# A change to a kernel

A Trainium2 kernel in raw Bass. Each change is traced through the code before it is run; then its result is given, and at the end why.

## The inputs

From the reference program:

~~~python
kernel_name = 'mk_sandwich_d2_jaxref_r8_f634f7'
~~~

The reference program's inputs, by name, type and shape:

~~~text
L0_attn_x: float32 [2, 512, 256]
L0_attn_rms_w: float32 [256]
L0_attn_wq: float32 [256, 256]
L0_attn_bq: float32 [256]
L0_attn_wk: float32 [256, 256]
L0_attn_bk: float32 [256]
L0_attn_wv: float32 [256, 256]
L0_attn_bv: float32 [256]
L0_attn_wo: float32 [256, 256]
L0_attn_bo: float32 [256]
L0_ffn_router_w: float32 [8, 256]
L0_ffn_down_w: float32 [8, 16, 256]
L0_ffn_up_w: float32 [8, 256, 16]
L1_attn_wq: float32 [256, 256]
L1_attn_wk: float32 [256, 256]
L1_attn_wv: float32 [256, 256]
L1_attn_wo: float32 [256, 256]
L1_attn_lq1: float32 [32]
L1_attn_lk1: float32 [32]
L1_attn_lq2: float32 [32]
L1_attn_lk2: float32 [32]
L1_ffn_router_w: float32 [256, 64]
L1_ffn_router_bias: float32 [64]
L1_ffn_wg: float32 [64, 256, 64]
L1_ffn_wu: float32 [64, 256, 64]
L1_ffn_wd: float32 [64, 64, 256]
L1_ffn_swg: float32 [2, 256, 256]
L1_ffn_swu: float32 [2, 256, 256]
L1_ffn_swd: float32 [2, 256, 256]
~~~

## The kernel

This version passes the check below. Parts that the changes do not touch are left out, as marked.

~~~python
from contextlib import ExitStack
import numpy as np
import concourse.bass as bass
from concourse import mybir
P = 128
B, S, D = 2, 512, 256
TOK = B * S
NT = TOK // P
TB = S // P
KT = D // P
HEADS0, HD0 = 16, 16
ROT = HD0 // 2
# ... lines 13 to 16 left out
E1, F1, TOPK1 = 64, 64, 4
# ... lines 18 to 21 left out
NEG = -1.0e30
# ... lines 23 to 67 left out
PAIRS = E1 // 2
NTILE = -(-(TOK * TOPK1 + PAIRS * (P - 1)) // P // 8) * 8
U = 8
LAG_GU, LAG_TA, LAG_D = 1, 3, 5
NBODY = NTILE // U
# ... lines 73 to 97 left out
def build(nc, x, rms_w, wqkv0, bqkv0, wo0, bo0, wrd0, up0, wqkv1, wo1, lvec, router1, rbias1, wgu1, wd1,
          wsgu, wsd, rope, ident_in, mask_in, before_in, out, h_dram, y_dram):
    f32, f32r, bf16, f16 = mybir.dt.float32, mybir.dt.float32r, mybir.dt.bfloat16, mybir.dt.float16
    u32, i32 = mybir.dt.uint32, mybir.dt.int32
    ALU, ACT, AX = mybir.AluOpType, mybir.ActivationFunctionType, mybir.AxisListType
    ctx = ExitStack()
    with ctx:
        def sb(name, shape, dt=f32):
            return ctx.enter_context(nc.sbuf_tensor(name, shape, dt))
        def at(name, offset, shape, dt):
            return nc.alloc_sbuf_tensor_at(name, shape, dt, offset=offset)
        def sem(name):
            return ctx.enter_context(nc.semaphore(name))
        X = sb("X", [P, NT, D])
# ... lines 112 to 135 left out
        ident = sb("ident", [P, P])
# ... lines 137 to 139 left out
        bqkv_sb = sb("bqkv_sb", [P, 3 * D])
# ... lines 141 to 175 left out
        AT = kf[:, 4 * P:8 * P].rearrange("p (r c) -> p r c", r=4)
        SG = RB[:, :].rearrange("p (r c) -> p r c", r=4)
        vf = VA[:, :, :, :].rearrange("p t h c -> p (t h c)")
        halfv = NT * TOPK1 * E1 // 2
        OHB = [vf[:, 2 * b * halfv:(2 * b + 1) * halfv].rearrange("p (t k e) -> p t k e", t=TB, k=TOPK1)
               for b in range(B)]
        PRDB = [vf[:, (2 * b + 1) * halfv:(2 * b + 2) * halfv].rearrange("p (t k e) -> p t k e", t=TB, k=TOPK1)
                for b in range(B)]
        NC = NT * TOPK1
        LO1 = [vf[:, (2 * b + 1) * halfv:(2 * b + 2) * halfv].bitcast(f16).rearrange("p (n c) -> p n c", n=NC // 2)
               for b in range(B)]
        HI1 = wq_sb[:, :, :].rearrange("p k c -> p (k c)").bitcast(f16).rearrange(
            "p (n c) -> p n c", n=NC)
        XGR = [XG[:, r, :] for r in range(U)] + [vf[:, r * D:(r + 1) * D] for r in range(RING - U)]
        wqf = wq_sb[:, :, :].rearrange("p k c -> p (k c)")
        CG = [wqf[:, r * D:(r + 1) * D] for r in range(6)] + [wo_sb[:, r, :] for r in range(KT)] + \
             [XGR[(NTILE - RING + r) % RING] for r in range(RING)]
        WSGU = q0[:, U * D:U * D + 8 * D].rearrange("p (n c) -> p n c", n=NSB)
        WSD = QK[:, :, :].rearrange("p a c -> p (a c)").rearrange("p (n c) -> p n c", n=NSB)
        SACT = [[OT[:, 2 * n + h, :] if n < 2 else
                 XN[:, 4 * h + 2 * (n - 2):4 * h + 2 * (n - 1), :].rearrange("p a c -> p (a c)") for h in range(B)]
                for n in range(NSB)]
        UPART = {u: H[:, 2 * (u - AT_ONCE):2 * (u - AT_ONCE) + 2, :].rearrange("p t c -> p (t c)") if u < 2 * NSB - 1 else RA[:, :]
                 for u in range(AT_ONCE, 2 * NSB)}
        MKF = kf[:, 4 * P:8 * P].rearrange("p (t e) -> p t e", e=E1)
        MK = sb("MK", [P, NT, E1], bf16)
        before = sb("before", [P, P], bf16)
        onesb = sb("onesb", [P, P], bf16)
        ones64 = sb("ones64", [P, E1])
        iota16 = sb("iota16", [P, P], f16)
        iotaf = RA[:, P:2 * P]
        tokid = sb("tokid", [P, NT])
        tile_no = sb("tile_no", [P, 1])
        count2, slots2, upto, past, step2 = (bqkv_sb[:, PAIRS * a:PAIRS * (a + 1)] for a in range(5))
# ... lines 210 to 216 stand in the diff
        tok_of = sb("tok_of", [P, NTILE], u32)
        ecol = sb("ecol", [P, 4])
        ediag = sb("ediag", [P, P], bf16)
        spare = bqkv_sb[:, 7 * PAIRS:7 * PAIRS + NTILE]
        next_slot = sb("next_slot", [P, 1])
        spread = sb("spread", [P, 1])
        odd = sb("odd", [P, 2, NTILE])
        tmax = sb("tmax", [P, TOPK1])
        unread = sb("unread", [1, TOPK1])
        tlast = sb("tlast", [TOPK1, 1])
        TABS = sb("TABS", [TOPK1, 1], i32)
        nmean = sb("nmean", [P, NT])
        nb = sb("nb", [P, NT])
        TABG = sb("TABG", [1, NTILE + 2 * U], i32)
        TABW = sb("TABW", [1, NTILE + 2 * U], i32)
        PSUM = ctx.enter_context(nc.psum_tensor("PSUM", [P, 8, 512], f32))
        def bank(n, k=1):
            return PSUM[:, n:n + k, :].rearrange("p a c -> p (a c)")
        s_ld = sem("s_ld")
        s_x0 = sem("s_x0")
        s_x = sem("s_x")
        s_id = sem("s_id")
        s_wc = sem("s_wc")
        s_w0 = sem("s_w0")
        s_w1 = sem("s_w1")
        s_w1o = sem("s_w1o")
        s_dv = sem("s_dv")
        s_ac = sem("s_ac")
        s_fill = sem("s_fill")
        s_pool = sem("s_pool")
        s_const = sem("s_const")
        s_mask = sem("s_mask")
        s_mk = sem("s_mk")
        s_var = sem("s_var")
# ... lines 251 to 266 left out
        s_mps = sem("s_mps")
        s_mrd = sem("s_mrd")
        s_neg = sem("s_neg")
        s_rqps = sem("s_rqps")
        s_rq = sem("s_rq")
        s_sc = sem("s_sc")
        s_p = sem("s_p")
        s_pv = sem("s_pv")
        s_pve = sem("s_pve")
        s_na = sem("s_na")
        s_otps = sem("s_otps")
        s_on = sem("s_on")
        s_ontps = sem("s_ontps")
        s_ont = sem("s_ont")
        s_wo = sem("s_wo")
        s_woe = sem("s_woe")
        s_qkve1 = sem("s_qkve1")
        s_ve = sem("s_ve")
        s_tevk = sem("s_tevk")
        s_woe1 = sem("s_woe1")
        s_rd = sem("s_rd")
        s_lmax = sem("s_lmax")
        s_ex = sem("s_ex")
        s_sig = sem("s_sig")
        s_aw = sem("s_aw")
        s_awps = sem("s_awps")
        s_awt = sem("s_awt")
        s_up = sem("s_up")
        s_upe = sem("s_upe")
        s_lamd = sem("s_lamd")
        s_lame = sem("s_lame")
        s_rt = sem("s_rt")
        s_rte = sem("s_rte")
        s_rex = sem("s_rex")
        s_oh = sem("s_oh")
# ... lines 302 to 308 stand in the diff
        s_wgu = sem("s_wgu")
        s_wd = sem("s_wd")
        s_ws = sem("s_ws")
        s_gu = sem("s_gu")
        s_sg = sem("s_sg")
        s_gt = sem("s_gt")
        s_gx = [sem(f"s_gx{r}") for r in range(RING)]
        s_tx = sem("s_tx")
        s_xe = sem("s_xe")
        s_gup = sem("s_gup")
        s_sgs = sem("s_sgs")
        s_a = sem("s_a")
        s_ta = sem("s_ta")
        s_ate = sem("s_ate")
        s_d = sem("s_d")
        s_ye = sem("s_ye")
        s_st = [sem(f"s_st{r}") for r in range(4)]
        s_yg = [sem(f"s_yg{c}") for c in range(NT)]
        s_sd = sem("s_sd")
        s_zero = sem("s_zero")
        s_zeroed = sem("s_zeroed")
        s_wk = sem("s_wk")
        s_tmax = sem("s_tmax")
        s_tmps = sem("s_tmps")
        s_last = sem("s_last")
        s_hn = sem("s_hn")
        s_mx = sem("s_mx")
        s_tvar = sem("s_tvar")
        s_trstd = sem("s_trstd")
        s_tfin = sem("s_tfin")
        s_tfin2 = sem("s_tfin2")
        s_out = sem("s_out")
        block = ctx.enter_context(nc.Block())
        def slot(l, m):
            if l == 0:
# ... lines 344 to 366 left out
        def high_parts(sc, did, settle, qp, kp, rq, rk, d):
            did(sc.activation(qp[:, :, 0:d].bitcast(f32r), rq, ACT.Copy))
            did(sc.activation(kp[:, :, 0:d].bitcast(f32r), rk, ACT.Copy))
            did(sc.activation(qp[:, :, d:2 * d].bitcast(f32r), rq, ACT.Copy))
            did(sc.activation(kp[:, :, 2 * d:3 * d].bitcast(f32r), rk, ACT.Copy), s_hi)
        def high_parts1(sc, did, qp, kp, rq, rk, d):
            did(sc.activation(qp[:, :, 0:d].bitcast(f32r), rq, ACT.Copy))
            did(sc.activation(kp[:, :, 0:d].bitcast(f32r), rk, ACT.Copy), s_hi)
# ... lines 375 to 377 left out
        def low_parts(pool, qp, kp, rq, rk, d):
            pool.tensor_tensor(qp[:, :, 2 * d:3 * d], rq, qp[:, :, 0:d], ALU.subtract)
            pool.tensor_tensor(kp[:, :, d:2 * d], rk, kp[:, :, 0:d], ALU.subtract).then_inc(s_pad, 1)
# ... lines 381 to 405 left out
        def _(sp):
            sp.dma_start(X[:, 0:TB, :], x[0:S, :].rearrange("(t p) d -> p t d", p=P)).then_inc(s_x0, 16)
            sp.dma_start(ident[:, :], ident_in).then_inc(s_id, 16)
            sp.dma_start(X[:, TB:NT, :], x[S:TOK, :].rearrange("(t p) d -> p t d", p=P)).then_inc(s_x, 16)
# ... lines 410 to 424 left out
            sp.dma_start(y_dram.rearrange("(n p) d -> p n d", p=P),
                         PR[:, 1, 0, 0:D].unsqueeze(1).broadcast_to([P, NTILE, D])).then_inc(s_zeroed, 16)
# ... lines 427 to 436 left out
            for n in range(4):
                e = slice(8 * n, 8 * (n + 1))
# ... lines 439 to 452 left out
            for r in range(4):
                sp.wait_ge(s_st[r], 16 * NTILE // 4)
            for c in range(NT):
# ... lines 456 to 459 left out
                sp.dma_start(out[c * P:(c + 1) * P, :], X[:, c, :]).then_inc(s_out, 16)
            sp.wait_ge(s_out, 16 * NT)
        @block.gpsimd
        def _(pool):
# ... lines 464 to 475 left out
            pool.iota(tokid[:, :], [[P, NT]], base=-TOK, channel_multiplier=1,
# ... lines 477 to 479 left out
            pool.iota(next_slot[:, :], [[1, 1]], base=1, channel_multiplier=P,
# ... lines 481 to 486 left out
            def keep_past(l, b, step):
                at = 2 * l + b
                q, chunk, half = at_step(step)
                tiles = PR[:, (NCH * (QUADS * at + q) + chunk) % PSLOTS, 2 * half:2 * half + 2, :]
# ... lines 491 to 514 left out
            for i in range(NTILE):
# ... lines 516 to 523 left out
            for j in range(NC):
                k, c = TOPK1 - 1 - j // NT, j % NT
                if c == 0:
                    _, stored = nc.values_load_multi_w_load_instructions(
                        TABS[k:k + 1, 0:1], engines=[mybir.EngineType.Pool], min_val=16, max_val=16 * NTILE // 4)
# ... lines 529 to 531 left out
                if j >= OWN:
                    pool.wait_ge(s_tx, NTILE - RING + j - OWN + 1)
                n = c * TOPK1 + k
# ... lines 535 to 537 left out
            for c in range(NT - 2):
                pool.wait_ge(s_hn, c + 1)
                pool.tensor_tensor(X[:, c, :], X[:, c, :], H[:, c, :], ALU.add).then_inc(s_tfin, 1)
        @block.tensor
        def _(pe):
            def turn_tokens(k, b, first):
                pe.wait_ge(s_xn, turn_no(k, b))
                for kt in range(KT):
                    for i in range(TB):
                        mm = pe.transpose(bank(first + kt)[:, i * P:(i + 1) * P],
                                          XN[:, b * TB + i, kt * P:(kt + 1) * P], ident[:, :])
# ... lines 549 to 558 left out
            def turn_padded0(b, i, again):
                c = b * TB + i
                pe.wait_ge(s_pad, c + 1)
                for n, (q, g0) in enumerate(tunits(0)):
# ... lines 563 to 568 left out
                    for g in range(4):
                        mm = pe.transpose(turn_bank(c, n)[:, g * P:(g + 1) * P], src[:, g * P:(g + 1) * P], ident[:, :])
# ... lines 571 to 576 left out
            def turn_again(b, i, o, no):
                pe.wait_ge(s_neg, b * TB + no + 1)
                for g in range(4):
                    mm = pe.transpose(o[:, g * P:(g + 1) * P], QP0[:, b, i, g * P:(g + 1) * P], ident[:, :])
                mm.then_inc(s_rqps, 1)
            def weigh(l, b, q, chunk):
# ... lines 583 to 587 left out
                for j in CHUNKS[chunk]:
                    for ones in range(1 + l):
                        for k in range(4):
                            m = map_of(l, 4 * q + k)
                            if ones:
# ... lines 593 to 601 left out
            def scores(l, b, step):
# ... lines 603 to 605 left out
                q, chunk, half = at_step(step)
                for j in CHUNKS[chunk]:
                    for k in (2 * half, 2 * half + 1):
# ... lines 609 to 633 left out
            def after0(b, step):
                for r in range(TB // 2):
                    tiles, at, n = (2 * r, 2 * r + 1), OUT0 + 3 * r, b * TB // 2 + r
                    if step == at:
# ... lines 638 to 642 left out
                        for t in range(2):
                            for g in range(4):
                                mm = pe.transpose(bank(6 + t)[:, g * P:(g + 1) * P],
                                                  OT[:, g, tiles[t] * P:(tiles[t] + 1) * P], ident[:, :])
                        mm.then_inc(s_otps, 1)
                    if step == at + 1:
                        pe.wait_ge(s_on, n + 1)
                        for kt in range(KT):
                            for t in range(2):
                                mm = pe.transpose(bank(6)[:, (2 * kt + t) * P:(2 * kt + t + 1) * P],
                                                  XN[:, b * TB + tiles[t], kt * P:(kt + 1) * P], ident[:, :])
# ... lines 654 to 674 left out
                if step == GATED:
                    pe.wait_ge(s_aw, b + 1)
                    for i in range(TB):
                        mm = pe.transpose(bank(6)[:, i * P:(i + 1) * P], RB[:, i * P:(i + 1) * P], ident[:, :])
# ... lines 679 to 701 left out
                if 0 <= i < TB:
# ... lines 703 to 705 left out
                    for n, (q, g0) in enumerate(tunits(1)):
# ... lines 707 to 712 left out
                        for g in range(4):
                            mm = pe.transpose(bank(n)[:, g * P:(g + 1) * P],
                                              QKP1[:, c % 2, q, (g0 + g) * P:(g0 + g + 1) * P], ident[:, :])
# ... lines 716 to 794 left out
                        pe.wait_ge(s_mrd, 2 * (n - 1))
                    for m in (2 * n, 2 * n + 1):
                        maxima(0, *MUNITS[m], bank(m % 4))
            pe.wait_ge(s_tev, 2 * NT)
            pe.wait_ge(s_qkve, NT)
            pe.wait_ge(s_const, 2)
            pe.wait_ge(s_w0, 64)
            pe.wait_ge(s_ld, 64)
            pe.wait_ge(s_rq, TB)
            pe.wait_ge(s_mrd, len(MUNITS))
            attend(0, 0, max_beside, MAX_STEPS)
            pe.wait_ge(s_rq, 2 * TB)
            attend(0, 1, lambda step: after0(0, step), AFTER0)
            pe.wait_ge(s_tev, 2 * NT + 2 * TB)
            pe.wait_ge(s_tevk, 2 * TB)
            pe.wait_ge(s_ve, TB)
            attend(1, 0, lambda step: after0(1, step), AFTER0)
            pe.wait_ge(s_tev, 2 * NT + 2 * NT)
            pe.wait_ge(s_tevk, 2 * NT)
            pe.wait_ge(s_ve, NT)
            attend(1, 1, lambda step: after1(0, step), AFTER1)
            for step in range(AFTER1):
                after1(1, step)
            shared_up(4, (0,))
            pe.wait_ge(s_oh, B)
            pe.wait_ge(s_gt, AT_ONCE)
            for c in range(NT):
                o = bank(4)[:, c * E1:(c + 1) * E1]
                pe.matmul(o, before[:, :], MK[:, c, :], start=True, stop=(c == 0))
                for c2 in range(c):
                    pe.matmul(o, onesb[:, :], MK[:, c2, :], start=False, stop=(c2 == c - 1))
            for c in range(NT):
                mm = pe.matmul(bank(7)[:, 0:E1], onesb[:, :], MK[:, c, :], start=(c == 0), stop=(c == NT - 1))
            mm.then_inc(s_rank, 1)
            shared_up(4, (1,))
# ... lines 830 to 842 stand in the diff
            def columns(tab, top, i):
                _, v = nc.values_load_multi_w_load_instructions(
                    tab[0:1, i:i + 4], engines=[mybir.EngineType.PE], min_val=0, max_val=top,
                    skip_runtime_bounds_check_because="the pair is at most 31")
                return v
            ups, downs = {}, {}
            def fetch_up(i):
                if i < NTILE + LAG_GU:
                    ups[i // 4] = columns(TABG, (PAIRS - 1) * KT * 2 * P, i)
            def fetch_down(i):
                if i < NTILE + LAG_D:
                    downs[i // 4] = columns(TABW, (PAIRS - 1) * D, i)
            def step(i):
                if i < NTILE:
                    pe.wait_ge(s_gx[i % RING], 16 * (i // RING + 1))
                    if i >= 2:
                        pe.wait_ge(s_xe, i - 1)
                    for kt in range(KT):
                        mm = pe.transpose(bank(i % 2)[:, kt * P:(kt + 1) * P], XGR[i % RING][:, kt * P:(kt + 1) * P], ident[:, :])
                    mm.then_inc(s_tx, 1)
                if i % 4 == 1:
                    fetch_down(i + 3)
                if 0 <= i - LAG_D:
                    t, r = i - LAG_D, (i - LAG_D) % 4
                    pe.wait_ge(s_ate, t + 1)
                    if t >= 2:
                        pe.wait_ge(s_ye, t - 1)
                    pe.matmul(bank(6 + r % 2)[:, 0:D], AT[:, r, :], WD[:, bass.ds(downs[i // 4][i % 4], D)],
                              start=True, stop=True).then_inc(s_d, 1)
                if i % 4 == 2:
                    fetch_up(i + 2)
                if 0 <= i - LAG_GU < NTILE:
                    t, r = i - LAG_GU, (i - LAG_GU) % 4
                    pe.wait_ge(s_xe, t + 1)
# ... lines 877 to 882 left out
                if 0 <= i - LAG_TA < NTILE:
# ... lines 884 to 887 left out
                    pe.transpose(bank(4 + r % 2)[:, 0:P], A[:, r, :], ident[:, :]).then_inc(s_ta, 1)
# ... lines 889 to 893 left out
            for i in range(NTILE + LAG_D):
# ... lines 895 to 899 left out
        def _(sc):
            last = [None, 0]
            counts = {}
            def did(ins, s=None):
                s = s or s_ac
                ins.then_inc(s, 1)
                counts[id(s)] = counts.get(id(s), 0) + 1
                last[:] = [s, counts[id(s)]]
            def settle():
                sc.wait_ge(last[0], last[1])
            def root(src, dst, bias, s):
                did(sc.activation(dst, src, ACT.Ln, bias=bias, scale=1.0))
                settle()
                did(sc.activation(dst, dst, ACT.Exp, scale=-0.5), s)
            def rstd_of(k, b):
                sc.wait_ge(s_var, norm_no(k, b))
                t = slice(b * TB, (b + 1) * TB)
                root(mv[:, t, 1], rstd[:, t], eps_sb[:, 0:1], s_rstd)
            def store_xt(k, b, first):
                sc.wait_ge(s_xtps, turn_no(k, b))
                for kt in range(KT):
                    ins = sc.activation(XT[:, b, kt, :], bank(first + kt), ACT.Copy,
                                        scale=rms_sb[:, kt:kt + 1] if k == 0 else 1.0)
                    did(ins, s_xt if kt == KT - 1 else None)
            def store_padded(b, i, u, q, g0, o):
                sc.wait_ge(s_tps, u + 1)
                dst = (QT if q else KTr)[:, b, g0:g0 + 4, i * P:(i + 1) * P]
                did(sc.activation(dst, o.rearrange("p (g c) -> p g c", g=4), ACT.Copy), s_tev)
            def store_again(b, i, o, no):
                sc.wait_ge(s_rqps, b * TB + no + 1)
                did(sc.activation(QT[:, b, 0:4, i * P:(i + 1) * P], o.rearrange("p (g c) -> p g c", g=4), ACT.Copy), s_rq)
            def attend(l, b, beside, steps):
                at = 2 * l + b
                for step in range(max(LAST_STEP + 1, steps)):
                    if step < STEPS:
                        q, chunk, half = at_step(step)
                        n = NCH * (QUADS * at + q) + chunk
                        sc.wait_ge(s_sc, at * STEPS + step + 1)
                        if n >= PSLOTS and not half:
                            sc.wait_ge(s_pv, n - PSLOTS + 1)
                        did(sc.activation(PR[:, n % PSLOTS, 2 * half:2 * half + 2, 0:WIDTH[chunk]],
                                          PSUM[:, 2 * half:2 * half + 2, 0:WIDTH[chunk]], ACT.Exp,
                                          scale=0.5 if l == 0 else 4.0), s_p)
# ... lines 943 to 946 left out
            def sums(l, b, q):
                if l:
# ... lines 949 to 954 left out
                    did(sc.activation(NA, NA, ACT.Exp, scale=-1.0), s_na)
# ... lines 956 to 959 left out
            def after0(b, step):
                for r in range(TB // 2):
                    if step == OUT0 + 3 * r + 1:
                        sc.wait_ge(s_ontps, b * TB // 2 + r + 1)
                        did(sc.activation(XT[:, b, :, 2 * r * P:2 * (r + 1) * P],
                                          bank(6).rearrange("p (k c) -> p k c", k=KT), ACT.Copy), s_ont)
# ... lines 966 to 970 left out
                if step == EXPS:
                    sc.wait_ge(s_lmax, b + 1)
                    did(sc.activation(exl[:, :, 0:E0], shl[:, :, 0:E0], ACT.Exp))
                    did(sc.activation(RB[:, :], RA[:, :], ACT.Exp, scale=-1.0), s_ex)
                    settle()
                    did(sc.activation(RB[:, :], RB[:, :], ACT.Ln, bias=eps_sb[:, 2:3], scale=1.0))
                    settle()
                    did(sc.activation(RB[:, :], RB[:, :], ACT.Exp, scale=-1.0), s_sig)
                if step == GATED:
                    sc.wait_ge(s_awps, b + 1)
                    did(sc.activation(RA[:, :], bank(6), ACT.Copy), s_awt)
                if step == TURN2:
                    store_xt(2, b, 6)
                for i in range(TB):
# ... lines 985 to 993 left out
                    if step == PREP + i:
# ... lines 995 to 1000 left out
                        did(sc.activation(QK[:, c % 2, :], bank(6 - 2 * (i % 2)), ACT.Copy), s_qkve1)
# ... lines 1002 to 1006 left out
            def shared_silu(u):
# ... lines 1008 to 1012 left out
                else:
                    did(sc.activation(SACT[u % NSB][u // NSB], bank(UP_BANK[u]), ACT.Silu))
                    did(sc.activation(UPART[u], bank(UP_BANK[u] + 1), ACT.Copy), s_sg)
# ... lines 1016 to 1018 left out
            def after1(b, step):
                for i in range(TB):
                    if step == OUT1 + i:
                        c = b * TB + i
                        sc.wait_ge(s_wo, NT // 2 + c + 1)
                        did(sc.activation(H[:, c, :], bank(6 + i % 2)[:, 0:D], ACT.Copy, scale=1.0 - LAMBDA_INIT), s_woe1)
                for k, at in ((5, ADD5), (6, NORM6)):
                    if step == at:
                        rstd_of(k, b)
                if step == TURN3:
                    store_xt(3, b, 6)
                if step == ROUTED_EXP and b == 0:
                    routed_exp(0)
                if step == NORM6 and b:
                    for u in range(AT_ONCE):
                        shared_silu(u)
            sc.preload_act_table_set("natural_log_exp_and_others")
            sc.wait_ge(s_const, 1)
            for b in range(B):
                rstd_of(0, b)
                sc.wait_ge(s_msq, b + 1)
                root(msq[:, b * TB:(b + 1) * TB], rr[:, b * TB:(b + 1) * TB], eps_sb[:, 0:1], s_rr)
            sc.wait_ge(s_wc, 64)
            for b in range(B):
                store_xt(0, b, 2 * b)
            sc.wait_ge(s_pool, 1)
            for kind, n in opening():
                if kind == "parts":
                    sc.wait_ge(s_ro, n + 1)
                    if n >= 2:
                        sc.wait_ge(s_tps, 2 * (n - 1))
                    high_parts(sc, did, settle, *parts0(n))
                if kind == "turn":
                    for half in range(2):
                        store_padded(n // TB, n % TB, 2 * n + half, *tunits(0)[half], turn_bank(n, half))
                if kind == "again":
                    store_again(0, n, bank(6), n)
            sc.wait_ge(s_lamd, 1)
            did(sc.activation(lam_sb[:, 2:4], lam_sb[:, 0:2], ACT.Exp), s_lame)
            sc.wait_ge(s_zeroed, 16)
            attend(0, 0, max_beside, MAX_STEPS)
            attend(0, 1, lambda step: after0(0, step), AFTER0)
            attend(1, 0, lambda step: after0(1, step), AFTER0)
# ... lines 1062 to 1069 stand in the diff
                fixed = isinstance(i, int)
                def wait(s, value):
                    if not fixed or value > 0:
                        sc.wait_ge(s, value)
                if not fixed or i < NTILE:
                    sc.wait_ge(s_tx, i + 1)
                    wait(s_gup, i - 3)
                    sc.activation(XGT[:, m % 4, :], bank(m % 2)[:, 0:D], ACT.Copy).then_inc(s_xe, 1)
                if not fixed or i >= 1:
                    r = (m - 1) % 4
                    sc.wait_ge(s_gup, i)
                    wait(s_a, i - 4)
                    sc.activation(SG[:, r, :], bank(2 + r % 2)[:, 0:2 * F1], ACT.Silu).then_inc(s_sgs, 1)
            for m in range(U):
                step(m, m)
            with sc.Fori(1, NBODY) as j:
                for m in range(U):
                    step(U * j + m, m)
            step(NTILE, 0)
            sc.preload_act_table_set("natural_log_exp_and_others")
            for g in range(NT // 2):
                t = slice(2 * g, 2 * g + 2)
                sc.wait_ge(s_tvar, g + 1)
                root(mv[:, t, 1], rstd[:, t], eps_sb[:, 0:1], s_trstd)
                if g < NT // 2 - 1:
                    settle()
                    for c in (2 * g, 2 * g + 1):
                        did(sc.activation(nb[:, c:c + 1], nmean[:, c:c + 1], ACT.Copy, scale=rstd[:, c:c + 1]))
                    settle()
                    for c in (2 * g, 2 * g + 1):
                        did(sc.activation(H[:, c, :], H[:, c, :], ACT.Identity, bias=nb[:, c:c + 1], scale=rstd[:, c:c + 1]), s_hn)
        @block.vector
        def _(dv):
            last = [None, 0]
            counts = {}
            def did(ins, s=None):
                s = s or s_dv
                ins.then_inc(s, 1)
                counts[id(s)] = counts.get(id(s), 0) + 1
                last[:] = [s, counts[id(s)]]
            def settle():
                dv.wait_ge(last[0], last[1])
# ... lines 1112 to 1118 left out
            def normalise(k, b, src, dst, s=None):
                dv.wait_ge(s_rstd, norm_no(k, b))
                for i in range(TB):
                    t = b * TB + i
                    did(dv.tensor_scalar(dst[:, t, :], src[:, t, :], mv[:, t, 0:1], rstd[:, t:t + 1],
                                         ALU.subtract, ALU.mult), s if i == TB - 1 else None)
            def add_norm(k, b):
                normalise(k, b, H, H)
                settle()
                t = slice(b * TB, (b + 1) * TB)
                did(dv.tensor_tensor(X[:, t, :], X[:, t, :], H[:, t, :], ALU.add))
                settle()
            def bc(ap, n):
                return ap.unsqueeze(1).broadcast_to([P, n, ap.shape[-1]])
# ... lines 1133 to 1135 left out
            for b in range(B):
                dv.wait_ge((s_x0, s_x)[b], 16)
                stats(0, b, X)
            for b in range(B):
                t = slice(b * TB, (b + 1) * TB)
                dv.wait_ge(s_rstd, b + 1)
                did(dv.tensor_tensor(msq[:, t], mv[:, t, 1], rstd[:, t], ALU.mult))
                settle()
                did(dv.tensor_tensor(msq[:, t], msq[:, t], rstd[:, t], ALU.mult), s_msq)
                normalise(0, b, X, H)
                dv.wait_ge(s_rr, b + 1)
                settle()
                for i in range(TB):
                    c = b * TB + i
                    did(dv.tensor_scalar(XN[:, c, :], H[:, c, :], rr[:, c:c + 1], None, ALU.mult),
# ... lines 1151 to 1159 left out
            def prepare0(b, i):
# ... lines 1161 to 1175 left out
                did(dv.tensor_tensor(ra, pairs[:, :, :, 0], bc(rope_sb[:, i, 0, :], 32), ALU.mult))
                did(dv.tensor_tensor(rb, pairs[:, :, :, 1], bc(rope_sb[:, i, 1, :], 32), ALU.mult))
                settle()
                did(dv.tensor_tensor(ra, ra, rb, ALU.add), s_ro)
            def maxima(b, m, i, n, o, last_head):
# ... lines 1181 to 1184 left out
                did(dv.tensor_tensor_reduce(MSK[m % 2][:, 0:nk], o[:, 0:nk], MASKQ[:, S - nk:S], op0=ALU.add, op1=ALU.max,
                                            scale=1.0, scalar=NEG, accum_out=mx[:, c, n:n + 1]), s_mrd)
                if last_head:
                    qp = QP0[:, b, i, :].rearrange("p (n c) -> p n c", c=32)
                    settle()
                    did(dv.tensor_scalar(qp[:, :, 3 * ROT].bitcast(f32r), mx[:, c, :], -1.0, None, ALU.mult))
                    settle()
                    did(dv.scalar_tensor_tensor(out=qp[:, :, 3 * ROT + 1], in0=mx[:, c, :], scalar=-1.0,
                                                in1=qp[:, :, 3 * ROT], op0=ALU.mult, op1=ALU.subtract), s_neg)
            def choose(b, E, k, lg, bias):
                src = lgs[:, :, 0:E]
                did(dv.tensor_reduce(red[:, 0:TB], lg, AX.X, ALU.max))
# ... lines 1197 to 1201 left out
                did(dv.tensor_tensor(shl[:, :, 0:E], lg, red[:, 0:TB].unsqueeze(2).broadcast_to([P, TB, E]), ALU.subtract))
# ... lines 1203 to 1208 left out
                did(dv.tensor_copy(idxf[:, :, 0:TOPK1], idx[:, :, 0:TOPK1]))
                for n in range(k):
                    settle()
                    did(dv.tensor_tensor((oh if n == 0 else oh2)[:, :, 0:E], bc(iota_f[:, 0:E], TB),
                                         idxf[:, :, n].unsqueeze(2).broadcast_to([P, TB, E]), ALU.is_equal))
# ... lines 1214 to 1216 left out
            def evacuate(l, b, q):
# ... lines 1218 to 1224 left out
                G, half = q // 2, q % 2
                dv.wait_ge(s_na, b * 4 + q + 1)
                settle()
                if half == 0:
                    did(dv.tensor_tensor(XT[:, b, G, :], bank(4), NA, ALU.mult), s_pve)
                else:
                    did(dv.scalar_tensor_tensor(out=NB, in0=bank(4), scalar=lam_sb[:, 1:2], in1=NA,
                                                op0=ALU.mult, op1=ALU.mult))
# ... lines 1233 to 1245 left out
            def after0(b, step):
                for r in range(TB // 2):
                    at, n = OUT0 + 3 * r, b * TB // 2 + r
                    if step == at:
# ... lines 1250 to 1253 left out
                        for t in range(2):
                            did(dv.tensor_tensor(XN[:, b * TB + 2 * r + t, :].rearrange("p (q k c) -> p q k c", k=4, c=HD0),
                                                 bank(6 + t).rearrange("p (q k c) -> p q k c", q=4, c=32)[:, :, :, 0:HD0],
                                                 den[:, t, :].rearrange("p (q k) -> p q k", q=4).unsqueeze(3).broadcast_to(
                                                     [P, 4, 4, HD0]), ALU.mult), s_on if t else None)
# ... lines 1259 to 1265 left out
                if step == ADD1:
                    add_norm(1, b)
                    stats(2, b, X)
                if step == NORM2:
                    normalise(2, b, X, XN, s_xn)
# ... lines 1271 to 1279 left out
                if step == EXPS:
                    dv.wait_ge(s_ex, b + 1)
                    settle()
                    did(dv.tensor_reduce(red[:, 0:TB], exl[:, :, 0:E0], AX.X, ALU.add))
                    did(dv.tensor_tensor(oh[:, :, 0:E0], oh[:, :, 0:E0], exl[:, :, 0:E0], ALU.mult))
# ... lines 1285 to 1288 left out
                    did(dv.tensor_tensor(oh[:, :, 0:E0], oh[:, :, 0:E0],
                                         red[:, TB:2 * TB].unsqueeze(2).broadcast_to([P, TB, E0]), ALU.mult))
                    did(dv.tensor_tensor(RB[:, :], RB[:, :], RA[:, :], ALU.mult))
                    settle()
                    for i in range(TB):
                        v = RB[:, i * P:(i + 1) * P].rearrange("p (e i) -> p e i", i=I0)
                        did(dv.tensor_tensor(v, v, oh[:, i, 0:E0].unsqueeze(2).broadcast_to([P, E0, I0]), ALU.mult),
# ... lines 1296 to 1302 left out
                if step == ADD3:
                    add_norm(3, b)
                    stats(4, b, X)
                if step == NORM4:
                    normalise(4, b, X, XN, s_xn)
# ... lines 1308 to 1310 left out
                for i in range(TB):
# ... lines 1312 to 1314 left out
                    if step == at:
# ... lines 1316 to 1319 left out
                        did(dv.tensor_reduce(ss[:, c % 2, :], RA[:, :].rearrange("p (m d) -> p m d", d=HH), AX.X, ALU.add), s_ss)
                    if step == at + 1:
                        dv.wait_ge(s_rs1, c + 1)
                        did(dv.tensor_tensor(q16, q16, rs1[:, c % 2, :].unsqueeze(2).broadcast_to([P, 32, HH]), ALU.mult), s_ro)
# ... lines 1324 to 1335 left out
            def weights(b):
                did(dv.tensor_tensor(PRDB[b], OHB[b], exl[:, :, :].unsqueeze(2).broadcast_to([P, TB, TOPK1, E1]), ALU.mult))
                settle()
                did(dv.tensor_reduce(wk[:, b * TB * TOPK1:(b + 1) * TB * TOPK1].rearrange("p (t k) -> p t k", k=TOPK1),
                                     PRDB[b], AX.X, ALU.add))
            def shared_gate(u):
                sact = SACT[u % NSB][u // NSB]
                dv.wait_ge(s_sg, u + 1)
                did(dv.tensor_tensor(sact, sact, bank(UP_BANK[u] + 1) if u < AT_ONCE else UPART[u], ALU.mult), s_gt)
            def after1(b, step):
# ... lines 1346 to 1348 left out
                if step == ADD5:
                    add_norm(5, b)
                    stats(6, b, X)
                if step == NORM6:
                    normalise(6, b, X, XN, s_xn)
# ... lines 1354 to 1356 left out
                t = slice(b * TB, (b + 1) * TB)
                if step == ROUTE:
# ... lines 1359 to 1368 left out
                    did(dv.tensor_tensor(OHB[b], iota_f[:, :].unsqueeze(1).unsqueeze(1).broadcast_to([P, TB, TOPK1, E1]),
                                         top[:, :, 0:TOPK1].unsqueeze(3).broadcast_to([P, TB, TOPK1, E1]), ALU.is_equal))
# ... lines 1371 to 1373 left out
                    with nc.allow_low_precision(reason="zeros and ones"):
# ... lines 1375 to 1388 left out
            for h in range(B):
                t = slice(h * TB, (h + 1) * TB)
                did(dv.tensor_tensor(H[:, t, :], H[:, t, :], bc(bo_sb[:, :], TB), ALU.add))
            did(dv.tensor_tensor(lv_sb[:, 0:4:2, :], lv_sb[:, 0:4:2, :], lv_sb[:, 1:4:2, :], ALU.mult))
            settle()
            did(dv.tensor_reduce(lam_sb[:, 0:2], lv_sb[:, 0:4:2, :], AX.X, ALU.add), s_lamd)
            did(dv.tensor_copy(iota16[:, :], iotaf[:, :]))
            dv.wait_ge(s_lame, 1)
            did(dv.tensor_tensor(lam_sb[:, 0:1], lam_sb[:, 3:4], lam_sb[:, 2:3], ALU.subtract))
# ... lines 1398 to 1404 left out
                after1(1, step)
            dv.wait_ge(s_rank, 1)
            per_expert = bank(7)[:, 0:E1].rearrange("p (g a) -> p g a", a=2)
            did(dv.tensor_copy(slot0, per_expert))
            settle()
            did(dv.tensor_tensor(count2, slot0[:, :, 0], slot0[:, :, 1], ALU.add))
            did(dv.tensor_copy(past, slot0[:, :, 0]))
            settle()
            did(dv.tensor_scalar(slots2, count2, (P - 1) / 2, 1.0 / P, ALU.add, ALU.mult))
            settle()
            did(dv.tensor_scalar(slots2, slots2, MAGIC, None, ALU.add))
            settle()
            did(dv.tensor_scalar(slots2, slots2, -MAGIC, float(P), ALU.add, ALU.mult))
            settle()
            did(dv.tensor_tensor_scan(upto, ones64[:, 0:PAIRS], slots2, 0.0, ALU.mult, ALU.add))
            settle()
            did(dv.scalar_tensor_tensor(out=slot0[:, :, 0], in0=upto, scalar=1.0, in1=slots2,
                                        op0=ALU.add, op1=ALU.subtract))
            settle()
            did(dv.tensor_tensor(slot0[:, :, 1], slot0[:, :, 0], past, ALU.add))
            rank = bank(4).rearrange("p (t e) -> p t e", e=E1)
            settle()
            did(dv.tensor_tensor(MKF, rank, bc(slot0.rearrange("p g a -> p (g a)"), NT), ALU.add))
            settle()
            did(dv.tensor_tensor(MKF, MKF, MK[:, :, :], ALU.mult))
            settle()
            for c in range(NT):
                did(dv.max(slot8[:, c, :], MKF[:, c, :]))
            settle()
            n4 = hi[:, :].rearrange("p (t k) -> p t k", k=TOPK1)
            slot4 = slot8[:, :, 0:TOPK1]
            did(dv.tensor_scalar(n4, slot4, -1.0 - (P - 1) / 2, 1.0 / P, ALU.add, ALU.mult))
            settle()
            did(dv.tensor_scalar(hi[:, :], hi[:, :], MAGIC, None, ALU.add))
# ... lines 1439 to 1476 stand in the diff
            pair_row, even_row = bank(7)[:, P:P + NTILE], bank(7)[:, P + NTILE:P + 2 * NTILE]
            did(dv.tensor_scalar(TABG[:, LAG_GU:LAG_GU + NTILE], pair_row[0:1, :], float(KT * 2 * P), None, ALU.mult))
            did(dv.tensor_scalar(TABW[:, LAG_D:LAG_D + NTILE], pair_row[0:1, :], float(D), None, ALU.mult))
            did(dv.tensor_scalar(odd[:, 0, :], even_row, tile_no[:, 0:1], None, ALU.is_gt))
            did(dv.tensor_scalar(odd[:, 1, :], even_row, tile_no[:, 0:1], None, ALU.is_le))
            did(dv.tensor_scalar(slotu[:, :].rearrange("p (t k) -> p t k", k=TOPK1), slot4, -1.0, None, ALU.add))
            dv.wait_ge(s_tok, 1)
            did(dv.tensor_scalar(spare[:, :], bank(5)[:, 0:NTILE], 0.0, spread[:, 0:1], ALU.is_equal, ALU.mult))
            settle()
            did(dv.scalar_tensor_tensor(out=tok_of[:, :], in0=bank(5)[:, 0:NTILE], scalar=float(TOK), in1=spare[:, :],
                                        op0=ALU.add, op1=ALU.add), s_idx)
            dv.wait_ge(s_tmps, 1)
            did(dv.tensor_reduce(tlast[:, :], bank(7)[0:TOPK1, 2 * P:3 * P], AX.X, ALU.max))
            dv.wait_ge(s_rex, B)
            weights(B - 1)
            settle()
            did(dv.tensor_reduce(wsum[:, 0:NT], wk[:, :].rearrange("p (t k) -> p t k", k=TOPK1), AX.X, ALU.add))
            settle()
            did(dv.reciprocal(wsum[:, NT:2 * NT], wsum[:, 0:NT]))
            settle()
            w3 = wk[:, :].rearrange("p (t k) -> p t k", k=TOPK1)
            did(dv.tensor_tensor(w3, w3, wsum[:, NT:2 * NT].unsqueeze(2).broadcast_to([P, NT, TOPK1]), ALU.mult), s_wk)
            for u in range(AT_ONCE, 2 * NSB):
                shared_gate(u)
            def step(i, m):
                fixed = isinstance(i, int)
                def has(lag):
                    return not fixed or 0 <= i - lag < NTILE
                def wait(s, value):
                    if not fixed or value > 0:
                        dv.wait_ge(s, value)
                if has(LAG_D):
                    t, r = i - LAG_D, (m - LAG_D) % 4
                    dv.wait_ge(s_d, t + 1)
# ... lines 1511 to 1520 left out
                if has(LAG_GU):
# ... lines 1522 to 1524 left out
                    for half in range(2):
                        par = odd[:, half, t:t + 1] if fixed else odd[:, half, bass.ds(t, 1)]
                        ins = dv.scalar_tensor_tensor(out=A[:, r, half * F1:(half + 1) * F1], in0=SG[:, r, half * F1:(half + 1) * F1], scalar=par,
                                                      in1=bank(2 + r % 2)[:, (2 + half) * F1:(3 + half) * F1], op0=ALU.mult, op1=ALU.mult)
# ... lines 1529 to 1531 left out
            did(dv.tensor_scalar(tlast[:, :], tlast[:, :], 1.5, 0.25, ALU.add, ALU.mult))
# ... lines 1533 to 1535 left out
            did(dv.tensor_scalar(TABS[:, :], tlast[:, :], -MAGIC, 16.0, ALU.add, ALU.mult), s_last)
# ... lines 1537 to 1539 left out
            for m in range(LAG_D):
                step(NTILE + m, m)
            mixed = 0
            for g in range(NT // 2):
                pair = (2 * g, 2 * g + 1)
                for c in pair:
                    dv.wait_ge(s_yg[c], 16 * TOPK1)
                if g:
                    dv.wait_ge(s_sd, 2 * g + 2)
                for q in range(TOPK1):
                    for c in pair:
                        n = c * TOPK1 + TOPK1 - 1 - q
# ... lines 1552 to 1554 left out
                        if g == 0 and q == 0:
                            did(dv.tensor_scalar(H[:, c, :], CG[q * NT + c], wk[:, n:n + 1], None, ALU.mult), s_mx)
                        else:
                            did(dv.scalar_tensor_tensor(out=H[:, c, :], in0=CG[q * NT + c], scalar=wk[:, n:n + 1],
                                                        in1=H[:, c, :] if q else shared, op0=ALU.mult, op1=ALU.add), s_mx)
# ... lines 1560 to 1573 left out
                did(dv.tensor_scalar(nmean[:, 2 * g:2 * g + 2], mv[:, 2 * g:2 * g + 2, 0], -1.0, None, ALU.mult), s_tvar)
            dv.wait_ge(s_trstd, NT // 2)
            for c in (NT - 2, NT - 1):
                did(dv.tensor_scalar(H[:, c, :], H[:, c, :], mv[:, c, 0:1], rstd[:, c:c + 1], ALU.subtract, ALU.mult))
                settle()
                did(dv.tensor_tensor(X[:, c, :], X[:, c, :], H[:, c, :], ALU.add), s_tfin2)
_ORDER = ["x", "rms_w", "wqkv0", "bqkv0", "wo0", "bo0", "wrd0", "up0", "wqkv1", "wo1", "lvec", "router1", "rbias1",
          "wgu1", "wd1", "wsgu", "wsd", "rope", "ident_in", "mask_in", "before_in"]
def constants():
# ... lines 1583 to 1590 left out
    past = np.where(a[None, :] <= a[:, None], 0.0, NEG).astype(np.float32)
    return {"rope": rope, "ident_in": np.eye(P, dtype=np.float32),
            "before_in": (a[:, None] < a[None, :]).astype(np.float32),
            "mask_in": np.ascontiguousarray(np.concatenate([np.zeros((P, S - P), np.float32), past], axis=1))}
def layouts(a):
# ... lines 1596 to 1599 left out
    def experts(w):
        return w.reshape(PAIRS, 2, KT, P, F1).transpose(0, 3, 2, 1, 4)
    def shared(w):
        return w.reshape(SH, KT, P, HS // P, P).transpose(0, 3, 2, 1, 4).reshape(NSB, P, KT * P)
    return {
# ... lines 1605 to 1615 left out
        "wgu1": c(np.stack([experts(wg), experts(wu)], axis=3).reshape(PAIRS, P, KT * 4 * F1)),
# ... lines 1617 to 1620 left out
def kernel(**inputs):
# ... lines 1622 to 1628 left out
    y_dram = nc.dram_tensor("expert_outputs", (NTILE * P, D), mybir.dt.float32).ap()
# ... lines 1630 to 1632 left out
~~~

## The check

Each version is built for the chip and then run in the instruction-level simulator with its race detector on. The run must end, and the outputs must be finite and agree with the reference within bounds. A version can fail by a data race, a semaphore race, a deadlock, NaN or inf, wrong values, a read of memory that it has not written, or a refusal by the build. The simulator fills memory that was never written with NaN and refuses most reads of bytes that still belong to an earlier tile.

## Change 1, to the kernel above

~~~diff
--- before.py
+++ after.py
@@ -210,7 +210,8 @@
         slot0 = bqkv_sb[:, 5 * PAIRS:7 * PAIRS].rearrange("p (g a) -> p g a", a=2)
         slot8 = sb("slot8", [P, NT, 8])
         hi = sb("hi", [P, NC])
-        lo = sb("lo", [P, NC])
+        hi16 = sb("hi16", [P, NC], f16)
+        lo16 = sb("lo16", [P, NC], f16)
         wk = sb("wk", [P, NC])
         wsum = sb("wsum", [P, 2 * NT])
         slotu = sb("slotu", [P, NC], u32)
@@ -302,7 +303,9 @@
         s_rank = sem("s_rank")
         s_ediag = sem("s_ediag")
         s_eps = sem("s_eps")
+        s_hi1 = sem("s_hi1")
         s_lo1 = sem("s_lo1")
+        s_named = sem("s_named")
         s_tok = sem("s_tok")
         s_idx = sem("s_idx")
         s_hd = [sem(f"s_hd{b}") for b in range(B)]
@@ -830,13 +833,15 @@
             for u in (5, 6, 7):
                 shared_up(u)
             for n in range(NC):
-                if n == 6:
+                if n == 8:
                     pe.wait_ge(s_tmax, 1)
                     pe.transpose(bank(7)[0:TOPK1, 2 * P:3 * P], tmax[:, :], ident[:, :]).then_inc(s_tmps, 1)
-                if n == 9:
+                if n == 16:
                     pe.wait_ge(s_ediag, 1)
                     pe.matmul(bank(7)[:, P:2 * P], onesb[:, :], ediag[:, :], start=True, stop=True).then_inc(s_eps, 1)
-                pe.wait_ge(s_lo1, n + 1)
+                if n % (2 * TOPK1) == 0:
+                    pe.wait_ge(s_lo1, n // (2 * TOPK1) + 1)
+                    pe.wait_ge(s_named, n // TOPK1 + 2)
                 mm = pe.matmul(bank(5)[:, 0:NTILE], LO1[n // (NC // 2)][:, n % (NC // 2), :], HI1[:, n, 0:NTILE],
                                start=(n == 0), stop=(n == NC - 1))
             mm.then_inc(s_tok, 1)
@@ -1062,8 +1067,19 @@
             attend(1, 1, lambda step: after1(0, step), AFTER1)
             for step in range(AFTER1):
                 after1(1, step)
+            def name_tokens(g):
+                sc.wait_ge(s_hi1, g + 1)
+                for c in (2 * g, 2 * g + 1):
+                    ones = HI1[:, TOPK1 * c:TOPK1 * (c + 1), 0:NTILE]
+                    did(sc.activation(ones, ones, ACT.Copy, scale=tokid[:, c:c + 1]), s_named)
             for u in range(AT_ONCE, 2 * NSB):
                 shared_silu(u)
+                if u == 5:
+                    name_tokens(0)
+                if u == 6:
+                    name_tokens(1)
+                    name_tokens(2)
+            name_tokens(3)
             routed_exp(1)
             sc.preload_act_table_set("silu_and_others")
             def step(i, m):
@@ -1439,38 +1455,39 @@
             settle()
             did(dv.tensor_scalar(hi[:, :], hi[:, :], -MAGIC, None, ALU.add))
             settle()
-            did(dv.scalar_tensor_tensor(out=lo[:, :].rearrange("p (t k) -> p t k", k=TOPK1), in0=n4, scalar=-float(P), in1=slot4,
-                                        op0=ALU.mult, op1=ALU.add))
-            settle()
-            did(dv.tensor_scalar(hi[:, :], hi[:, :], 1.0, None, ALU.add))
-            settle()
-            for n in range(NC):
-                did(dv.tensor_scalar(HI1[:, n, 0:NTILE], iota16[:, 0:NTILE], hi[:, n:n + 1], tokid[:, n // TOPK1:n // TOPK1 + 1],
-                                     ALU.is_equal, ALU.mult))
-                did(dv.tensor_scalar(LO1[n // (NC // 2)][:, n % (NC // 2), :], iota16[:, :], lo[:, n:n + 1], None,
-                                     ALU.is_equal), s_lo1)
-                if n == 2:
-                    did(dv.tensor_reduce(tmax[:, :], hi[:, :].rearrange("p (t k) -> p k t", k=TOPK1), AX.X, ALU.max), s_tmax)
-                if n == 3:
-                    did(dv.tensor_scalar(past, upto, next_slot[:, 0:1], None, ALU.is_lt))
-                    did(dv.tensor_tensor(step2[:, 0:PAIRS - 1], slot0[:, 1:PAIRS, 1], slot0[:, 0:PAIRS - 1, 1], ALU.subtract))
-                    did(dv.memset(step2[:, PAIRS - 1:PAIRS], 0.0))
-                if n == 4:
+            with nc.allow_low_precision(reason="whole numbers up to 128"):
+                did(dv.scalar_tensor_tensor(out=lo16[:, :].rearrange("p (t k) -> p t k", k=TOPK1), in0=n4, scalar=-float(P), in1=slot4,
+                                            op0=ALU.mult, op1=ALU.add))
+                settle()
+                did(dv.tensor_scalar(hi16[:, :], hi[:, :], 1.0, None, ALU.add))
+            settle()
+            did(dv.tensor_scalar(past, upto, next_slot[:, 0:1], None, ALU.is_lt))
+            did(dv.tensor_tensor(step2[:, 0:PAIRS - 1], slot0[:, 1:PAIRS, 1], slot0[:, 0:PAIRS - 1, 1], ALU.subtract))
+            did(dv.memset(step2[:, PAIRS - 1:PAIRS], 0.0))
+            G1 = 2 * TOPK1
+            for g in range(NC // G1):
+                n = slice(g * G1, (g + 1) * G1)
+                half = slice(g * G1 % (NC // 2), g * G1 % (NC // 2) + G1)
+                did(dv.tensor_tensor(HI1[:, n, 0:NTILE], iota16[:, 0:NTILE].unsqueeze(1).broadcast_to([P, G1, NTILE]),
+                                     hi16[:, n].unsqueeze(2).broadcast_to([P, G1, NTILE]), ALU.is_equal), s_hi1)
+                if g == 0:
                     settle()
                     did(dv.tensor_reduce(ecol[:, 0:1], past, AX.X, ALU.add))
                     did(dv.tensor_tensor(step2, step2, past, ALU.mult))
-                if n == 5:
+                if g == 1:
+                    settle()
+                    did(dv.tensor_scalar(ecol[:, 3:4], ecol[:, 1:2], slot0[:, 0, 1:2], next_slot[:, 0:1], ALU.add, ALU.subtract))
+                    did(dv.tensor_scalar(ediag[:, 0:NTILE], ident[:, 0:NTILE], ecol[:, 2:3], None, ALU.mult))
+                did(dv.tensor_tensor(LO1[g // 2][:, half, :], iota16[:, :].unsqueeze(1).broadcast_to([P, G1, P]),
+                                     lo16[:, n].unsqueeze(2).broadcast_to([P, G1, P]), ALU.is_equal), s_lo1)
+                if g == 0:
+                    did(dv.tensor_reduce(tmax[:, :], hi16[:, :].rearrange("p (t k) -> p k t", k=TOPK1), AX.X, ALU.max), s_tmax)
                     settle()
                     did(dv.tensor_reduce(ecol[:, 1:2], step2, AX.X, ALU.add))
                     did(dv.tensor_scalar(ecol[:, 2:3], ecol[:, 0:1], float(PAIRS - 1), None, ALU.min))
-                if n == 6:
-                    settle()
-                    did(dv.tensor_scalar(ecol[:, 3:4], ecol[:, 1:2], slot0[:, 0, 1:2], next_slot[:, 0:1], ALU.add, ALU.subtract))
-                    did(dv.tensor_scalar(ediag[:, 0:NTILE], ident[:, 0:NTILE], ecol[:, 2:3], None, ALU.mult))
-                if n == 7:
+                if g == 1:
                     settle()
                     did(dv.tensor_scalar(ecol[:, 3:4], ecol[:, 3:4], 0.0, float(P), ALU.max, ALU.min))
-                if n == 8:
                     settle()
                     did(dv.tensor_scalar(ediag[:, NTILE:2 * NTILE], ident[:, 0:NTILE], ecol[:, 3:4], None, ALU.mult), s_ediag)
             dv.wait_ge(s_eps, 1)
~~~

### Trace

1. Hunks in order.
- Allocation: `lo` (f32 [P, NC]) becomes `hi16` and `lo16` (f16 [P, NC]).
- Semaphores: `s_hi1` and `s_named` are added.
- Tensor: the side jobs in the token loop move from n=6 and n=9 to n=8 and n=16; the per-n wait on `s_lo1` becomes one wait per eight n, plus a wait on `s_named`.
- Scalar: `name_tokens(g)` multiplies `HI1` in place by `tokid`, placed among the `shared_silu` calls and before `routed_exp(1)`.
- Vector: 32 pairs of compares become 4 groups of `tensor_tensor` compares; the `past`, `step2`, `ecol`, `ediag` and `tmax` work is moved.

2. Shapes. TOK=1024, NT=8, TB=4, PAIRS=32. NTILE: 4096 + 32*127 = 8160, which gives 64 tiles, a multiple of 8. NC=32, `halfv`=1024, so each `LO1[b]` is 2048 f16 = 16 x 128. `G1`=8, so g runs 0..3. `half` is 0:8, 8:16, 0:8, 8:16 in `LO1[0]`, `LO1[0]`, `LO1[1]`, `LO1[1]`. The tensor queue reads `LO1[n // 16][:, n % 16, :]`; n=8 lies in group 1 and n=24 in group 3, slots 8:16 of `LO1[1]`. They match. The compares have shapes [P, 8, 64] and [P, 8, 128] on all three operands.

3. Space: 32 f32 were 128 bytes per partition; two 32-element f16 tensors are 64 + 64 = 128. No growth.

4. Exactness. `lo16 = slot4 - 128*tile` lies in 1..128 and `hi16 = tile + 1` in 1..64; f16 holds both exactly. `tokid` starts at `base=-TOK`, channel multiplier 1, so its magnitude is at most 1024 over the tokens, and f16 holds integers to 2048. The product 1*tokid is therefore exact. A zero times a negative `tokid` is a zero of one sign or the other, as it was in the old compare-and-multiply; `is_equal` with 0.0 in `spare` still holds. `hi` itself no longer receives +1, but the printed consumers, the `HI1` compare and `tmax`, now read `hi16`, which has it.

5. Does the vector queue read anything it has just written without a wait? The skill on VectorE states that program order does not make such a read safe.
- `lo16` reads `n4`, a view of `hi`, after `settle()`. `hi16` reads `hi`; another `settle()` precedes the groups.
- `past` and `step2` are written, then the g=0 `HI1` compare, then `settle()` on `s_hi1`>=1, then the reduce of `past` and `step2 * past`. The memset touches only column 31, which the subtract leaves alone.
- After `LO1` g=0 and `tmax`, `settle()` on `s_tmax`; then the reduce of `step2` and the min of `ecol[:, 0:1]`.
- g=1: compare, `settle()` on `s_hi1`>=2; `ecol[:, 3:4]` from `ecol[:, 1:2]`, and `ediag` from `ecol[:, 2:3]`.
- `LO1` g=1, `settle()`, clamp, `settle()`, second half of `ediag` with `s_ediag`.
VectorE is a strict FIFO, so the last increment stands for the earlier ones. Every dependent read has a wait.

6. Counts. `s_hi1` gains 1 per group; the scalar queue waits g+1. `s_named` gains two per call. The tensor queue at n=0 waits `s_lo1`>=1, `s_named`>=2; n=8: 2 and 4; n=16: 3 and 6; n=24: 4 and 8. Totals are 4 and 8. Each semaphore has one incrementing engine in order, so no other increment can meet the wait early.

7. `HI1` sharing. `name_tokens(g)` touches rows 4c..4c+3 for c=2g, 2g+1, exactly 8g..8g+7, after `sc.wait_ge(s_hi1, g + 1)`. Vector's next group is a disjoint row range. The tensor read of row n follows `s_named`, hence both writes. The two activations in a call touch disjoint rows and need no settle between them. Later writers of the alias (`CG` through `wqf`) come after `s_last`, which follows `dv.wait_ge(s_tok, 1)`; `s_tok` follows all the matmuls.

8. Does the scalar queue see `tokid` written? Pool's `iota` writes it and that increment's line is left out. The old vector code read `tokid` in the removed compare, and no wait was removed from the diff, so the vector queue's ordering against Pool still precedes the `s_hi1` increments. The scalar queue inherits it through `s_hi1`.

9. Could the engines form a cycle? Vector, from `s_rank` to `s_eps`, waits only on its own settles, so `s_hi1` reaches 4 unaided. The scalar queue runs silu 3, silu 4, silu 5, name 0, silu 6, names 1 and 2, silu 7, name 3. The tensor queue issues `shared_up(5)` to `shared_up(7)` before the first token matmul, so a wait for an earlier silu is met once the name calls get their vector increments. The tensor wait `s_named`>=8 needs name 3, after silu 7, whose `shared_up(7)` is already issued. The side-job waits at n=8 and n=16, on `s_tmax` and `s_ediag`, need vector g=0 and g=1 only. `routed_exp(1)` is needed only at `s_rex`, after `s_tok`. The bodies of `shared_up` and `shared_silu` are left out; nothing printed closes a cycle.

10. PSUM. The n=8 transpose and n=16 matmul share bank 7. Vector's copy of `per_expert` precedes `s_tmax` in its queue, and its reads of `pair_row` follow `s_eps`, issued after both tensor writes. The later matmul's `start=True` clears bits, not data, as the skill on PSUM states, so the transposed columns 256..383 survive. Bank 5's accumulation opens at n=0 and closes at n=31. The new `s_named` waits only delay tensor writes relative to scalar reads.

11. Operand legality. A per-partition `scale` with `ACT.Copy` already stands in `store_xt`; f16 in SBUF has no PSUM word rule. All vector inputs start at partition 0, so there is no quadrant mismatch. `lo16` and `hi16` are written inside `allow_low_precision`, and `tmax` stays f32 for its transpose. Copy is filler in every table set, so the silu or exp tables do not matter.

12. Weighing. The riskiest new access is the scalar read-modify-write of `HI1` between two engines; `sc.wait_ge(s_hi1, g + 1)` and `pe.wait_ge(s_named, n // TOPK1 + 2)` close it. The remaining doubt sits in the omitted bodies, chiefly hidden waits in `shared_up` and any hidden use of `lo`. No printed line leads to a failure, so a pass is expected.

Verdict before the run: it passes the check (chance of passing: 86 in 100).

### Result

The version passed the check. It also gave the right result on a Trainium2 chip.

## Why change 1 passed

A near version failed with a data race:

~~~text
RaceCondition: Single-core race (core 0)
READ(bqkv_sb) without proper synchronization with prior op WRITE(bqkv_sb) which is DVE instruction #730, but this READ is only synchronized with DVE instructions through #729.
Prior Instruction I-6972 : DVE TensorScalarPtr wait:S[s_dv]>=337 out=[dt.float32@bqkv_sb_set+96:[[768, 128], [1, 32]]] in=[dt.float32@bqkv_sb_set+64:[[768, 128], [1, 32]], dt.float32@next_slot_set:[[1, 128], [1, 1]]] op0=AluOpType.is_lt reverse0=False op1=AluOpType.bypass reverse1=False apply_transpose=False is_tensor_scalar_addr=False is_scalar_tensor_tensor=False is_tensor_tensor_scan=False negate_second_output=False  update:S[s_dv]++1
[cut]
~~~

From that version to this one:

~~~diff
--- before.py
+++ after.py
@@ -1472,4 +1472,5 @@
                                      hi16[:, n].unsqueeze(2).broadcast_to([P, G1, NTILE]), ALU.is_equal), s_hi1)
                 if g == 0:
+                    settle()
                     did(dv.tensor_reduce(ecol[:, 0:1], past, AX.X, ALU.add))
                     did(dv.tensor_tensor(step2, step2, past, ALU.mult))
~~~

The weakest place is the vector queue at g == 0. `past` is now written just before the group loop, and only the subtract and the memset on `step2` and the `HI1` compare stand between it and `tensor_reduce(ecol[:, 0:1], past, AX.X, ALU.add)`. The `settle()` at the head of that `if g == 0:` block waits for the compare's `s_hi1` increment, which follows the `past` and `step2` writes in the same in-order queue.

The near version lacks exactly that line. Its message names the write: `op0=AluOpType.is_lt`, output `bqkv_sb_set+96`, 32 columns, input `next_slot`. That is `past`, since 3 * PAIRS = 96. The read is synchronised only through #729, one short of write #730. The message is cut before the reader; it is likely that reduce, the first later read of `past`.

The rule is from the VectorE skill page: the DRAIN does not make a same-engine read-after-write safe. The page lists one intervening DVE op among the things that removed staleness on the chip, yet the checker still reported the race with those three instructions in between, so it asks for a wait.

The earlier kernel wrote `past` at n == 3 and began its n == 4 block with `settle()`.

The other new handoffs are closed by `sc.wait_ge(s_hi1, g + 1)` and the tensor queue's `s_lo1` and `s_named` waits.

The trace in hindsight. Step 5 decided it: it lists the g=0 compare, then "`settle()` on `s_hi1`>=1, then the reduce", the very line the near version lacks. No step's conclusion is found false, but step 8's "no wait was removed from the diff" is too broad: the diff removes `pe.wait_ge(s_lo1, n + 1)` and some `settle()` calls, though no vector wait on another engine. The pass settles, for the simulator, the doubts left by omitted bodies: the `shared_up` and `shared_silu` waits in step 9, the `iota` increment behind `tokid` in step 8, the gather waits in step 7, and any hidden use of `lo`. Step 12 ranked the `HI1` rewrite as the riskiest access; the near version shows the `past` read was at least as exposed.

To carry over. When vector work is regrouped so that a write and its same-engine read move to new places, check that a wait covering that write still precedes the read; unrelated instructions in between did not satisfy the checker here.
